# A change to a kernel

A Trainium2 kernel in raw Bass. Each change is traced through the code before it is run; then its result is given, and at the end why.

## The inputs

The reference program's inputs, by name, type and shape:

~~~text
x: float32 [2, 1024, 256]
ctx_1024: float32 [2, 77, 256]
mask_BxS2_bf1: bool [2, 77]
mask_Bx1x1xS2_ik0: int32 [2, 1, 1, 77]
L0_attn_Wq: float32 [256, 256]
L0_attn_Wk: float32 [256, 256]
L0_attn_Wv: float32 [256, 256]
L0_attn_Wo: float32 [256, 256]
L0_attn_W_down_kv: float32 [256, 64]
L0_attn_W_up_k: float32 [64, 256]
L0_attn_W_up_v: float32 [64, 256]
L0_xattn_Wq: float32 [256, 256]
L0_xattn_bq: float32 [256]
L0_xattn_Wk: float32 [256, 256]
L0_xattn_bk: float32 [256]
L0_xattn_Wv: float32 [256, 256]
L0_xattn_bv: float32 [256]
L0_xattn_Wo: float32 [256, 256]
L0_xattn_bo: float32 [256]
L0_ffn_w1: float32 [1024, 256]
L0_ffn_b1: float32 [1024]
L0_ffn_w2: float32 [256, 1024]
L0_ffn_b2: float32 [256]
L1_attn_Wq: float32 [256, 256]
L1_attn_bq: float32 [256]
L1_attn_Wk: float32 [256, 256]
L1_attn_bk: float32 [256]
L1_attn_Wv: float32 [256, 256]
L1_attn_bv: float32 [256]
L1_attn_Wo: float32 [256, 256]
L1_attn_bo: float32 [256]
L1_attn_random_matrix: float32 [16, 64]
L1_xattn_Wq: float32 [256, 256]
L1_xattn_bq: float32 [256]
L1_xattn_Wk: float32 [256, 256]
L1_xattn_bk: float32 [256]
L1_xattn_Wv: float32 [256, 256]
L1_xattn_bv: float32 [256]
L1_xattn_Wo: float32 [256, 256]
L1_xattn_bo: float32 [256]
L1_ffn_Wg: float32 [256, 8]
L1_ffn_bg: float32 [8]
L1_ffn_W1: float32 [8, 256, 1024]
L1_ffn_b1: float32 [8, 1024]
L1_ffn_W2: float32 [8, 1024, 256]
L1_ffn_b2: float32 [8, 256]
~~~

## The kernel

This version passes the check below. Parts that the changes do not touch are left out, as marked.

~~~python
from contextlib import ExitStack
import numpy as np
import concourse.bass as bass
from concourse import mybir
F32 = mybir.dt.float32
BF16 = mybir.dt.bfloat16
U32 = mybir.dt.uint32
I32 = mybir.dt.int32
ALU = mybir.AluOpType
ACT = mybir.ActivationFunctionType
AX = mybir.AxisListType.X
P = 128
B, S, D, H = 2, 1024, 256, 16
HD = D // H
T = B * S
KD = D // P
HP = P // HD
NT = T // P
TPG = 4
NG = NT // TPG
G = TPG * P
QT = S // P
C = 77
# ... lines 24 to 27 left out
E = 8
SLOT_TILES = 2 * NT + E - 1
# ... lines 30 to 41 left out
    def did(self, ins):
        ins.then_inc(self.sem, 1)
        self.n += 1
    def wait(self):
        self.eng.wait_ge(self.sem, self.n)
class Core:
    def __init__(self, nc):
        self.nc, self.block = nc, 0
        self.sems, self.zeroed = [], []
    def sb(self, ctx, name, shape, dt=F32):
        return ctx.enter_context(self.nc.sbuf_tensor(f"{name}_sb", list(shape), dt))
# ... lines 53 to 58 stand in the diff
        for s in self.sems:
            self.nc.gpsimd.sem_clear(s)
        self.sems, self.zeroed = [], self.sems
        self.block += 1
class Incoming:
    def __init__(self, nc, name, copies):
        self.done, self.copies, self.started = nc.alloc_semaphore(name=name), copies, False
    def start(self, eng):
        if not self.started:
            for dst, src in self.copies:
                eng.dma_start(dst, src).then_inc(self.done, 16)
# ... lines 70 to 75 left out
def load_tokens(k, d, ahead):
# ... lines 77 to 79 left out
    with nc.Block() as block:
        @block.sync
        def _(sp):
# ... lines 83 to 86 left out
            sp.dma_start(k.ident[:, :], d["c_ident"]).then_inc(small_in, 16)
            sp.dma_start(k.hmask[:, :], d["c_hmask"]).then_inc(small_in, 16)
            for arriving in ahead:
                arriving.start(sp)
            sp.wait_ge(small_in, 2 * 16)
        @block.vector
        def _(dve):
            for t in range(NT):
                if t % TPG == 0:
                    dve.wait_ge(x_in[t // TPG], 16)
                dve.bn_stats(k.stats[:, t, :], k.x[:, t, :])
    k.stats_known = True
def normalise(k, loads, keep=None, arriving=(), ahead=()):
    nc = k.nc
# ... lines 101 to 106 stand in the diff
        var = k.sb(c, f"var{sid}", [P, NT])
        std = k.sb(c, f"std{sid}", [P, NT])
        std2 = k.sb(c, f"std2{sid}", [P, NT])
        rstd = k.sb(c, f"rstd{sid}", [P, NT])
        if keep is None:
            ring = k.sb(c, f"xn{sid}", [P, 2 * TPG, D])
        def xn(t):
            return ring[:, t % (2 * TPG), :] if keep is None else keep[:, t, 0:D]
        @block.sync
        def _(sp):
            for dst, src in loads:
# ... lines 118 to 124 left out
        def _(dve):
            own = Steps(dve, dve_own)
            if not k.stats_known:
# ... lines 128 to 149 left out
                dve.tensor_scalar(xn(t), k.x[:, t, :], mv[:, t, 0:1], rstd[:, t:t + 1],
                                  ALU.subtract, ALU.mult).then_inc(xn_ready, 1)
        @block.scalar
        def _(act):
            act.wait_ge(var_ready, 1)
            act.activation(std[:, :], var[:, :], ACT.Sqrt).then_inc(std_ready, 1)
            for g in range(NG):
                act.wait_ge(turned, g + 1)
                for kd in range(KD):
                    act.activation(k.xt[:, kd, g * G:(g + 1) * G], k.ps[:, 2 * (g % 2) + kd, :],
# ... lines 160 to 165 stand in the diff
                    pe.wait_ge(xn_ready, g * TPG + j + 1)
                    for kd in range(KD):
                        last = pe.transpose(k.ps[:, 2 * (g % 2) + kd, j * P:(j + 1) * P],
                                            xn(g * TPG + j)[:, kd * P:(kd + 1) * P], k.ident[:, :])
                last.then_inc(turned, 1)
def project_out(k, w, bias, attn, ahead=()):
    nc = k.nc
    k.next_block()
    bias_in, biased = k.sem("bias_in"), k.sem("biased")
    turned, at_done = k.sem("turned"), k.sem("at_done")
    out_ready, added = k.sem("out_ready"), k.sem("added")
    with ExitStack() as c, nc.Block() as block:
# ... lines 178 to 193 left out
        def _(pe):
            def turn(g):
                wait(pe, at_done, KD * (g - 1))
                for j in range(TPG):
                    for kd in range(KD):
                        last = pe.transpose(k.ps[:, 2 * (g % 2) + kd, j * P:(j + 1) * P],
                                            attn[:, g * TPG + j, kd * P:(kd + 1) * P], k.ident[:, :])
# ... lines 201 to 233 left out
        k.stats_known = True
def project_normalise(k, bias, attn, loads, ahead=(), arrived=()):
# ... lines 236 to 247 left out
    with ExitStack() as c, nc.Block() as block:
# ... lines 249 to 255 left out
        def turned_bank(g, kd):
            return 2 * g + kd
# ... lines 258 to 273 left out
        def _(pe):
            for a in arrived:
                a.wait(pe)
            def turn(g):
                wait(pe, at_done, KD * (g - 1))
                for j in range(TPG):
                    for kd in range(KD):
                        last = pe.transpose(k.ps[:, 2 * (g % 2) + kd, j * P:(j + 1) * P],
                                            attn[:, g * TPG + j, kd * P:(kd + 1) * P], k.ident[:, :])
                last.then_inc(turned, 1)
            def turn_normalised(g):
                if g < 2:
# ... lines 286 to 291 stand in the diff
                    else:
                        pe.wait_ge(xn_by_dve, t - FIRST + 1)
                    for kd in range(KD):
                        j = t % TPG
                        last = pe.transpose(k.ps[:, turned_bank(g, kd), j * P:(j + 1) * P],
                                            attn[:, t, kd * P:(kd + 1) * P], k.ident[:, :])
                last.then_inc(xn_turned, 1)
            turn(0)
            for g in range(NG):
                if g + 1 < NG:
                    turn(g + 1)
# ... lines 303 to 314 left out
        def _(act):
            act.activation(warm[:, :], k.ident[0:1, 0:1], ACT.Sqrt).then_inc(table_own, 1)
# ... lines 317 to 325 left out
            def copy_turned(g):
                act.wait_ge(xn_turned, g + 1)
                for kd in range(KD):
                    act.activation(k.xt[:, kd, g * G:(g + 1) * G], k.ps[:, turned_bank(g, kd), :], ACT.Copy).then_inc(xt_done, 1)
# ... lines 330 to 397 left out
        k.stats_known = False
def latent_projections(k, v_heads, fade, fade_in, stacks, later):
    nc = k.nc
    k.next_block()
    wsum_ready, wkv_ready, wkv_done = k.sem("wsum_ready"), k.sem("wkv_ready"), k.sem("wkv_done")
    lat_ready, lat_done = k.sem("lat_ready"), k.sem("lat_done")
    qk_ready, faded, part1_done, rest1_done, part2_done, part3_done = (
        k.sem("qk_ready"), k.sem("faded"), k.sem("part1_done"), k.sem("rest1_done"), k.sem("part2_done"), k.sem("part3_done"))
    v_ready, v_done = k.sem("v_ready"), k.sem("v_done")
    bound_own, largest_ready, largest_turned = k.sem("bound_own"), k.sem("largest_ready"), k.sem("largest_turned")
    SLOTS = PART_SLOTS
    stored, parts = stacks.stored, stacks.parts
    constants = k.sem("constants")
    scale = 1.0 / 16.0
# ... lines 412 to 417 stand in the diff
        wsum = k.sb(c, "wsum", [P, KD, D])
        wkv = k.sb(c, "wkv", [P, KD, L])
        lat = k.sb(c, "lat", [L, T])
        rest = k.sb(c, "rest", [P, 4, G])
        extremes = k.sb(c, "extremes", [P, 2, NP])
        sides = k.sb(c, "sides", [P, 2])
        side_max = k.sb(c, "side_max", [1, 2])
        bound = k.sb(c, "bound", [1, 1])
        @block.tensor
        def _(pe):
# ... lines 428 to 446 left out
            for g in range(NG):
# ... lines 448 to 457 left out
                if g == 0:
                    latent_weights()
                    latent(0)
                pe.wait_ge(lat_done, g + 1)
                for m in range(KD):
                    n = 4 * g + 2 + m
                    wait(pe, faded, 2 * (n - 3))
                    pe.matmul(k.ps[:, 2 + m, :], k.wuk[:, m * P:(m + 1) * P], lat[:, rows],
                              start=True, stop=True).then_inc(qk_ready, 1)
                if g + 1 < NG:
# ... lines 468 to 473 stand in the diff
            last.then_inc(largest_turned, 1)
        @block.vector
        def _(dve):
            own = Steps(dve, bound_own)
            dve.tensor_tensor(wsum[:, :, :], k.w["wk_t"][:, :, :], k.w["wv_t"][:, :, :], ALU.add).then_inc(wsum_ready, 1)
            def apply_fade(e):
                n, version = divmod(e, 2)
                dve.wait_ge(qk_ready, n + 1)
                wait(dve, part3_done, e - 3)
                side = version if is_query(e) else 1 - version
# ... lines 484 to 489 left out
            def subtract_first(e):
                dve.wait_ge(part1_done, e + 1)
                dve.tensor_tensor(rest[:, e % 4, :], rest[:, e % 4, :], parts[:, e % SLOTS, 0, :],
# ... lines 493 to 518 left out
        def _(pool):
            own = Steps(pool, constants)
            own.did(pool.memset(stacks.vh[:, :, :, :, :], 0.0))
            own.did(pool.tensor_copy(stacks.ident_b[:, :], k.ident[:, :]))
# ... lines 523 to 525 left out
            for e in range(NV):
                pool.wait_ge(part2_done, e + 1)
                pool.wait_ge(rest1_done, e + 1)
                pool.tensor_tensor(parts[:, e % SLOTS, 2, :], rest[:, e % 4, :], parts[:, e % SLOTS, 1, :],
                                   ALU.subtract).then_inc(part3_done, 1)
        @block.scalar
        def _(act):
# ... lines 533 to 535 left out
            def first_part(e):
                act.wait_ge(faded, e + 1)
                wait(act, stored[e % SLOTS], 16 * (e // SLOTS))
                act.activation(parts[:, e % SLOTS, 0, :], rest[:, e % 4, :], ACT.Copy).then_inc(part1_done, 1)
            def second_part(e):
                act.wait_ge(rest1_done, e + 1)
                act.activation(parts[:, e % SLOTS, 1, :], rest[:, e % 4, :], ACT.Copy).then_inc(part2_done, 1)
# ... lines 543 to 559 left out
                    copy_values(g * TPG + r - 4)
        @block.sync
        def _(sp):
            for e in range(NV):
                n, version = divmod(e, 2)
                g, s = divmod(n, 4)
                b, half = divmod(g, 2)
                m = s % 2
                scratch = stacks.q_scratch if s < 2 else stacks.k_scratch
                sp.wait_ge(part3_done, e + 1)
                rows = slice(b * D + m * P, b * D + (m + 1) * P)
# ... lines 571 to 580 stand in the diff
HEADS = 4
VW = 32
PART_SLOTS = 6
FADED = 2 * 2 * NG * KD
def parts_stored(eng, stacks, count):
    for x in range(PART_SLOTS):
        eng.wait_ge(stacks.stored[x], 16 * len(range(x, count, PART_SLOTS)))
def load_stacks(eng, stacks, g, piece):
    n, half = divmod(g, 2)
    b, first = divmod(n * HEADS, H)
    rows = slice(b * D + first * HD, b * D + (first + HEADS) * HD)
    q_part, k_part = [(0, 0), (0, 1), (0, 2), (1, 0), (1, 1), (2, 0)][piece]
    dst = slice(piece, 6 * HD, 6)
    if half == 0:
        eng.dma_start(stacks.k[dst, n % 2, :, :, :].rearrange("p v h n -> p v (h n)"),
                      stacks.k_scratch[:, k_part, rows, :].rearrange("v (p h) n -> p v (h n)", h=HEADS)
                      ).then_inc(stacks.arrived[g % 3], 16)
    eng.dma_start(stacks.q[dst, g % 3, :, :, :].rearrange("p v h n -> p v (h n)"),
                  stacks.q_scratch[:, q_part, half, rows, :].rearrange("v (p h) n -> p v (h n)", h=HEADS)
                  ).then_inc(stacks.arrived[g % 3], 16)
def stacks_arrived(eng, stacks, g):
    eng.wait_ge(stacks.arrived[g % 3], 16 * sum(6 if x % 2 else 12 for x in range(g % 3, g + 1, 3)))
def latent_attention(k, v_heads, attn, decay, inner, stacks):
    nc = k.nc
    k.next_block()
    scored, peaked, peaks_split, peaks_turned, peaks_copied, peaks_in = (
        k.sem("scored"), k.sem("peaked"), k.sem("peaks_split"), k.sem("peaks_turned"), k.sem("peaks_copied"), k.sem("peaks_in"))
# ... lines 608 to 611 left out
    GROUPS = 2 * B * H // HEADS
# ... lines 613 to 617 left out
    UNITS = 4 * (HEADS + 1) + 4 * HEADS
    KEY_ORDER = [[4, 0, 5, 1, 6, 2, 7, 3], [0, 4, 1, 5, 2, 6, 3, 7]]
    PV_BANK = 7
    def on_diagonal(i):
        return i % 2 == 1
    def unit_index(g, i, h):
        return g * UNITS + i * HEADS + i // 2 + h
# ... lines 625 to 629 left out
    for g in range(GROUPS):
        if g == 0:
            ring.append((peaks_copied, 1))
        for i in range(QT):
            for h in range(HEADS):
                ring.append((exp_done, unit_index(g, i, h) + 1))
            if i == TURN_STEP and g + 1 < GROUPS:
                ring.append((peaks_copied, g + 2))
# ... lines 638 to 648 left out
    with ExitStack() as c, nc.Block() as block:
# ... lines 650 to 668 left out
        def _(sp):
            def store_peaks(g):
                sp.wait_ge(peaks_copied, g + 1)
                sp.dma_start(stacks.q[ROWS:ROWS + PARTS, g % 3, :, :, :].rearrange("p v h n -> p (v h n)"),
                             peak_rows[:, g % 2, :]).then_inc(peaks_in, 16)
            for g in range(1, 3):
                for piece in range(6):
                    load_stacks(sp, stacks, g, piece)
            store_peaks(0)
            for g in range(1, GROUPS):
                store_peaks(g)
                if g + 2 < GROUPS:
                    sp.wait_ge(key_scored, g * UNITS)
                    if g + 2 == GROUPS // B:
                        parts_stored(sp, stacks, FADED)
                    for piece in range(6):
                        load_stacks(sp, stacks, g + 2, piece)
        @block.tensor
        def _(pe):
            def scores(tile):
                g, x = divmod(tile, TILES)
                h, j = divmod(x, TPG)
                if x == 0:
                    stacks_arrived(pe, stacks, g)
                wait(pe, peaked, tile - 1)
                edge = (g % 2 * TPG + j + 1) * P
                for version in range(2):
                    for half in range(2):
                        lo, hi = max(half * G, 0 if version == 0 else edge), min((half + 1) * G, edge if version == 0 else S)
                        if lo < hi:
                            last = pe.matmul(k.ps[:, 2 * (tile % 2) + half, lo - half * G:hi - half * G],
                                             stacks.q[0:ROWS, g % 3, version, h, j * P:(j + 1) * P],
                                             stacks.k[0:ROWS, g // 2 % 2, version, h, lo:hi], start=True, stop=True)
                last.then_inc(scored, 1)
            def key_product(g, i, h, bank, version, lo, hi, at):
                kt = key_tile(g, i)
                return pe.matmul(k.ps[:, bank, at:at + hi - lo],
# ... lines 706 to 725 left out
            def sum_values(s):
# ... lines 727 to 732 left out
                if on_diagonal(i):
                    pe.wait_ge(selected, s // 2 + 1)
                    lo = block_of(g, i) * P
                    for h in range(HEADS):
                        pe.matmul(k.ps[VW * h:VW * (h + 1), PV_BANK, lo:lo + P], vh[:, n % 2, h, kt, :],
                                  probs_d[:, s // 2 % 2, h, :], start=False, stop=False, skip_group_check=True)
                for h in range(HEADS):
                    last = pe.matmul(k.ps[VW * h:VW * (h + 1), PV_BANK, :], vh[:, n % 2, h, kt, :], probs_of(s)[:, h, :],
                                     start=i == 0, stop=i == QT - 1, skip_group_check=True)
                last.then_inc(summed, 1)
            def turn_peaks(g):
                item = (peaks_copied, g + 1)
                pe.wait_ge(peaks_split, g + 1)
                wait_for_bank(pe, item)
                pe.matmul(k.ps[0:PARTS * 2 * TILES, bank_of(item), 0:P],
                          peak_parts[:, g % 2, :, :, :].rearrange("p r v t -> p (r v t)"),
                          ident_b[:, :], start=True, stop=True).then_inc(peaks_turned, 1)
            def turn_mix(g):
                item = (weighted, g + 1)
                pe.wait_ge(mix_copied, g + 1)
                wait_for_bank(pe, item)
                for j in range(TPG):
                    last = pe.transpose(k.ps[:, bank_of(item), j * P:(j + 1) * P], mix[:, g % 2, j * P:(j + 1) * P], k.ident[:, :])
# ... lines 756 to 761 stand in the diff
                for i in range(QT):
                    if g * QT + i >= 2:
                        sum_values(g * QT + i - 2)
                    for x in range(2):
                        for h in range(2 * x, 2 * x + 2):
                            key_scores(g, i, h)
                        if tile_at(g, i, x) < GROUPS * TILES:
                            scores(tile_at(g, i, x))
                    if i == TURN_STEP and g + 1 < GROUPS:
                        turn_peaks(g + 1)
                    if on_diagonal(i):
                        diagonal_scores(g, i)
                    if i == 3 and g > 0:
                        turn_mix(g - 1)
# ... lines 776 to 781 stand in the diff
            def stage_values(n):
                b, first = divmod(n * HEADS, H)
                wait(pool, summed, (n - 1) * 2 * QT)
                pool.tensor_copy(vh[:, n % 2, :, :, 0:HD], v_heads[:, b * H + first:b * H + first + HEADS, :, :]).then_inc(v_staged, 1)
            def split_peaks(g):
                parts = [peak_parts[:, g % 2, r, :, :] for r in range(PARTS)]
                both = peak[:, g % 2, :].unsqueeze(1).to_broadcast([P, 2, TILES])
                pool.wait_ge(peaked, (g + 1) * TILES)
                wait(pool, peaks_turned, g - 1)
                own.did(pool.tensor_copy(parts[0], both))
                own.wait()
# ... lines 793 to 819 left out
        def _(dve):
            def weight(g):
                b, first = divmod(g // 2 * HEADS, H)
# ... lines 823 to 827 left out
                dve.tensor_tensor(attn[:, t:t + TPG, first * HD:(first + HEADS) * HD].rearrange("p j (h d) -> p j h d", d=HD),
# ... lines 829 to 834 left out
            def highest(tile):
# ... lines 836 to 838 left out
                wait(dve, peaked, tile - 1)
                dve.nop(nofuse=True)
                dve.tensor_tensor_reduce(out=junk[:, tile % 2, :], in0=tile_scores(tile), in1=inner[:, window(tile)],
                                         scale=1.0, scalar=-3.0e38, op0=ALU.mult, op1=ALU.max,
                                         accum_out=peak[:, g % 2, x:x + 1]).then_inc(peaked, 1)
# ... lines 844 to 859 left out
            def clipped_path():
                own = Steps(dve, clip_own)
                def clipped_highest(tile):
# ... lines 863 to 874 left out
                    dve.tensor_reduce(peak[:, g % 2, x:x + 1], junk[:, 0, :], AX, ALU.max).then_inc(peaked, 1)
                    dve.wait_ge(peaked, tile + 1)
# ... lines 877 to 912 left out
            with dve.If(inside > 0):
                dve.nop(nofuse=True).then_inc(released, GROUPS * UNITS)
# ... lines 915 to 918 left out
        def _(act):
# ... lines 920 to 931 left out
            def copy_peaks(g):
                act.wait_ge(peaks_turned, g + 1)
                wait(act, peaks_in, (g - 1) * 16)
                act.activation(peak_rows[:, g % 2, :], k.ps[0:PARTS * 2 * TILES, bank_of((peaks_copied, g + 1)), 0:P],
                               ACT.Copy).then_inc(peaks_copied, 1)
            def copy_mix(g):
                act.wait_ge(summed, (g + 1) * QT)
                wait(act, mix_turned, g - 1)
                act.activation(mix[:, g % 2, :], k.ps[:, PV_BANK, :], ACT.Copy).then_inc(mix_copied, 1)
# ... lines 941 to 954 left out
def context_operands(k, c, d, layer, mask, fill, fill_value):
# ... lines 956 to 958 left out
    o.tiles = [k.sb(c, f"ctx{sid}", [P, KD, B * C]), k.sb(c, f"bq{sid}", [P, KD]), k.sb(c, f"bk{sid}", [P, KD]),
               k.sb(c, f"bv{sid}", [C, D]), k.sb(c, f"mask{sid}", [P, B * C], mask.dtype), k.sb(c, f"fill{sid}", [P, P]),
               k.sb(c, f"keymask{sid}", [C, B], mask.dtype)]
    sources = [d["c_ctx_t"].rearrange("(k p) n -> p k n", p=P), d[f"L{layer}_xattn_bq"], d[f"L{layer}_xattn_bk"],
               d[f"L{layer}_xattn_bv"].partition_broadcast(C), mask.partition_broadcast(P), fill,
# ... lines 964 to 966 left out
def cross_attention(k, attn, wq, wk, wv, operands, later, ternary=None):
# ... lines 968 to 971 left out
    q_ready, q_done = k.sem("q_ready"), k.sem("q_done")
    scored, peaked, peaks_split, peaks_turned, peaks_copied = (
        k.sem("scored"), k.sem("peaked"), k.sem("peaks_split"), k.sem("peaks_turned"), k.sem("peaks_copied"))
    split_own, parts_zeroed = k.sem("split_own"), k.sem("parts_zeroed")
    key_scored, exp_done, mixed, mix_copied = k.sem("key_scored"), k.sem("exp_done"), k.sem("mixed"), k.sem("mix_copied")
    mix_turned, inverted, weighted = k.sem("mix_turned"), k.sem("inverted"), k.sem("weighted")
    summed, scaled, rounded = k.sem("summed"), k.sem("scaled"), k.sem("rounded")
    RG = 4
    PAIR = 2
    SLOTS = KD * PAIR
    UNITS = NG * SLOTS
    VW = 32
    PARTS = 3
    AHEAD = 6
    FIRST = 10
    TAIL_BANKS = [7, 0, 2, 4]
    TOTALS = 2 * NT - 5
    scale = 1.0 / 4.0
    with ExitStack() as c, nc.Block() as block:
        sid = k.block
        ctx_sb, bq_sb, bk_sb, bv_sb, mask_sb, fill_sb, keymask_sb = operands.tiles
        hidden = k.sb(c, f"hidden{sid}", [P, B * C])
        keep = k.sb(c, f"keep{sid}", [P, B * C])
        hidden4 = k.sb(c, f"hidden4{sid}", [P, B, SLOTS, C], BF16)
        fill_b = k.sb(c, f"fillb{sid}", [P, P], BF16)
        key_fill = k.sb(c, f"keyfill{sid}", [C, B])
        parity = k.sb(c, f"parity{sid}", [P, PAIR])
        pick = k.sb(c, f"pick{sid}", [P, SLOTS])
        minus_one = k.sb(c, f"minus_one{sid}", [P, SLOTS, C], BF16)
        ident_b = k.sb(c, f"identb{sid}", [P, P], BF16)
        kt = k.sb(c, f"kt{sid}", [P, KD, B * C])
        kb = k.sb(c, f"kb{sid}", [P, PAIR, KD, B * C])
        va = k.sb(c, f"va{sid}", [C, B, H, VW])
        qt = k.sb(c, f"qt{sid}", [P, KD, T])
        peak = k.sb(c, f"peak{sid}", [P, TPG, RG, SLOTS])
        peak_rest = k.sb(c, f"peakrest{sid}", [P, RG, SLOTS])
        peak_parts = k.sb(c, f"peakparts{sid}", [P, 2, TPG, RG, 32], BF16)
        peak_t = k.sb(c, f"peakt{sid}", [P, T], BF16)
        pt = k.sb(c, f"pt{sid}", [C, 2, RG, G])
        inv = k.sb(c, f"inv{sid}", [P, 2, H])
        mix = k.sb(c, f"mix{sid}", [P, 2, SLOTS, G])
# ... lines 1013 to 1029 left out
        def _(pe):
            for m in range(KD):
                for kd in range(KD):
                    pe.matmul(k.ps[:, m, 0:B * C], wk[:, kd, m * P:(m + 1) * P], ctx_sb[:, kd, :],
                              start=kd == 0, stop=kd == KD - 1)
            for b in range(B):
                for kd in range(KD):
                    last = pe.matmul(k.ps[0:C, 2 + b, 0:D], ctx_sb[:, kd, b * C:(b + 1) * C], wv[:, kd, :],
                                     start=kd == 0, stop=kd == KD - 1)
            last.then_inc(kv_ready, 1)
            def project(n):
                g, m = divmod(n, KD)
                wait(pe, q_done, n if n >= KD * 2 else n - 1)
                if n >= KD * 2:
                    pe.wait_ge(peaks_copied, 1 if n < KD * NG - 1 else 2)
# ... lines 1045 to 1048 left out
            def scores(t, half):
                b, g, i = t // QT, t // TPG, 2 * t + half
                pe.wait_ge(q_done, KD * (g + 1))
                wait(pe, peaked, i - 2 if i < FIRST else i)
                if i == TOTALS and ternary is not None:
                    pe.wait_ge(summed, 3)
                    pe.matmul(k.ps[:, 2 * set_of(t, half), 510:512], ones[:, :], part[:, :], start=True, stop=True)
                for r in range(2 * half, 2 * half + 2):
                    pe.matmul(k.ps[:, 2 * set_of(t, half) + r % 2, 0:SLOTS * C], fill_b[32 * r:32 * r + 3, :],
                              hidden4[32 * r:32 * r + 3, b, :, :].rearrange("p s n -> p (s n)"), start=True, stop=True)
                for kd in range(KD):
                    for r in range(2 * half, 2 * half + 2):
                        rows = slice(32 * r, 32 * r + 32)
                        last = pe.matmul(k.ps[:, 2 * set_of(t, half) + r % 2, kd * PAIR * C:(kd + 1) * PAIR * C],
                                         qt[rows, kd, t * P:(t + 1) * P], kb[rows, :, kd, b * C:(b + 1) * C],
                                         start=False, stop=True, skip_group_check=True)
                last.then_inc(scored, 1)
            def turn_peaks(g):
                pe.wait_ge(peaks_split, TPG * (g + 1))
                if g < 2:
                    pe.wait_ge(q_done, [KD * 2, KD * NG - 1][g])
# ... lines 1070 to 1074 left out
            def key_scores(n):
                g, s = divmod(n, SLOTS)
                b, (kd, j) = g * TPG // QT, divmod(s, PAIR)
                tokens = slice(g * G, (g + 1) * G)
                if n == 0:
                    pe.wait_ge(peaked, FIRST - 1)
                wait(pe, exp_done, 2 * n)
                for r in range(RG):
                    rows = slice(32 * r, 32 * r + 32)
                    pe.matmul(k.ps[0:C, r, :], kb[rows, j, kd, b * C:(b + 1) * C], qt[rows, kd, tokens],
                              start=True, stop=False)
                if s == 0:
                    pe.wait_ge(peaks_copied, g + 1)
                for r in range(RG):
                    rows = slice(32 * r, 32 * r + PARTS * SLOTS)
                    last = pe.matmul(k.ps[0:C, r, :], minus_one[rows, s, :], peak_t[rows, tokens],
# ... lines 1091 to 1093 left out
            def mix_values(n):
                g, s = divmod(n, SLOTS)
# ... lines 1096 to 1098 left out
                if n == 0:
                    pe.wait_ge(q_done, KD * 2)
# ... lines 1101 to 1104 left out
            def turn_mix(t):
                g, q = divmod(t, TPG)
                pe.wait_ge(mix_copied, SLOTS * (g + 1))
                if turn_bank(t) == 7:
                    pe.wait_ge(q_done, KD * NG)
                    wait(pe, weighted, t)
                    pe.wait_ge(peaks_copied, min(NG, (t + 5) // TPG + 1))
                for s in range(SLOTS):
                    kd, j = divmod(s, PAIR)
                    heads = k.ps[:, turn_bank(t), :].rearrange("p (a r j x) -> p a r j x", a=KD, r=RG, j=PAIR)[:, kd, :, j, :]
                    last = pe.transpose(heads, mix[:, g % 2, s, q * P:(q + 1) * P], k.ident[:, :])
                last.then_inc(mix_turned, 1)
            project(0)
            project(1)
            pe.wait_ge(operands_done, 1)
# ... lines 1120 to 1137 stand in the diff
                    project(KD * 2 + n)
                if n > SLOTS:
                    turn_mix(n - SLOTS - 1)
                if n + AHEAD < NT:
# ... lines 1142 to 1149 stand in the diff
            own = Steps(pool, split_own)
            pool.memset(peak_parts[:, :, :, :, :], 0.0).then_inc(parts_zeroed, 1)
            pool.wait_ge(parts_zeroed, 1)
            for t in range(NT):
                g, j = divmod(t, TPG)
                parts = [peak_parts[:, g % 2, j, :, x * SLOTS:(x + 1) * SLOTS] for x in range(PARTS)]
                pool.wait_ge(peaked, 2 * (t + 1))
                wait(pool, peaks_turned, g - 1)
                own.did(pool.tensor_copy(parts[0], peak[:, j, :, :]))
                own.wait()
                own.did(pool.tensor_tensor(peak_rest[:, :, :], peak[:, j, :, :], parts[0], ALU.subtract))
# ... lines 1161 to 1176 left out
        def _(dve):
# ... lines 1178 to 1183 left out
            own.did(dve.tensor_reduce(pick[:, :], k.ident[:, :].rearrange("p (r a n) -> p n r a", r=RG, n=SLOTS)[:, :, :, 0:PARTS],
                                      mybir.AxisListType.XY, ALU.add))
            own.did(dve.tensor_copy(ident_b[:, :], k.ident[:, :]))
# ... lines 1187 to 1191 left out
            own.did(dve.tensor_scalar(minus_one[:, :, :], pick[:, :].unsqueeze(2).to_broadcast([P, SLOTS, C]), -1.0, None, ALU.mult))
            for b in range(B):
                own.did(dve.tensor_copy(hidden4[:, b, :, :], hidden[:, b * C:(b + 1) * C].unsqueeze(1).to_broadcast([P, SLOTS, C])))
            dve.wait_ge(kv_ready, 1)
            for m in range(KD):
                own.did(dve.tensor_scalar(kt[:, m, :], k.ps[:, m, 0:B * C], bk_sb[:, m:m + 1], scale,
                                          ALU.add, ALU.mult))
            own.wait()
            own.did(dve.tensor_tensor(kt[:, :, :], kt[:, :, :], keep[:, :].unsqueeze(1).to_broadcast([P, KD, B * C]), ALU.mult))
# ... lines 1201 to 1203 left out
            for b in range(B):
                own.did(dve.tensor_tensor(va[:, b, :, 0:HD], k.ps[0:C, 2 + b, 0:D].rearrange("p (h d) -> p h d", d=HD),
# ... lines 1206 to 1208 left out
            def highest(t, half):
# ... lines 1210 to 1213 left out
                bank = 2 * set_of(t, half)
                if n == TOTALS and ternary is not None:
                    own.did(dve.tensor_scalar(mean[:, :], k.ps[:, bank, 510:512], 1.0 / (F * D), 1e-5, ALU.mult, ALU.max))
                dve.tensor_reduce(peak[:, t % TPG, 2 * half:2 * half + 2, :],
                                  k.ps[:, bank:bank + 2, 0:SLOTS * C].rearrange("p r (s n) -> p r s n", n=C),
                                  AX, ALU.max).then_inc(peaked, 1)
# ... lines 1220 to 1226 left out
            for t in range(AHEAD + 1):
                for half in range(2):
                    highest(t, half)
            for n in range(1, UNITS):
                if n + AHEAD < NT:
                    highest(n + AHEAD, 0)
                if n > SLOTS:
                    weight(n - SLOTS - 1)
                if n + AHEAD < NT:
                    highest(n + AHEAD, 1)
# ... lines 1237 to 1241 left out
            for t in range(UNITS - SLOTS - 1, NT):
                weight(t)
        @block.scalar
        def _(act):
            def copy_q(n):
                g, m = divmod(n, KD)
                act.wait_ge(q_ready, n + 1)
                act.activation(qt[:, m, g * G:(g + 1) * G], k.ps[:, q_bank(n), :], ACT.Identity,
                               bias=bq_sb[:, m:m + 1]).then_inc(q_done, 1)
            def copy_peaks(g):
                act.wait_ge(peaks_turned, g + 1)
                act.activation(peak_t[:, g * G:(g + 1) * G], k.ps[:, 7, :], ACT.Copy).then_inc(peaks_copied, 1)
            def exponential(n, half):
                b, h = n // SLOTS * TPG // QT, 2 * n + half
# ... lines 1256 to 1258 left out
                act.activation(pt[:, n % 2, 2 * half:2 * half + 2, :], k.ps[0:C, 2 * half:2 * half + 2, :], ACT.Exp,
                               bias=key_fill[:, b:b + 1]).then_inc(exp_done, 1)
            def copy_mix(n):
                g, s = divmod(n, SLOTS)
# ... lines 1263 to 1271 left out
            for n in range(1, UNITS):
# ... lines 1273 to 1276 left out
                if n % SLOTS == 2 and n + 2 < UNITS:
                    copy_peaks(n // SLOTS + 1)
# ... lines 1279 to 1285 left out
            copy_mix(UNITS - 1)
class Ternary:
    pass
def ternary_ffn(k, w1q, w2q, winv, b1, b2):
# ... lines 1290 to 1293 left out
    squared, rms_ready, scaled = k.sem("squared"), k.sem("rms_ready"), k.sem("scaled")
# ... lines 1295 to 1302 left out
    with ExitStack() as c, nc.Block() as block:
# ... lines 1304 to 1354 left out
        def _(dve):
            own = Steps(dve, own_sem)
            if not k.stats_known:
# ... lines 1358 to 1373 left out
            dve.wait_ge(rms_ready, 1)
# ... lines 1375 to 1395 left out
            dve.wait_ge(rms_ready, 2)
# ... lines 1397 to 1416 left out
        def _(pool):
            own = Steps(pool, pool_own)
            pool.memset(rounding[:, :], ROUND).then_inc(constants, 1)
            pool.tensor_copy(identb[:, :], k.ident[:, :]).then_inc(constants, 1)
# ... lines 1421 to 1436 left out
        def _(act):
# ... lines 1438 to 1440 left out
            for t in range(0, NT, 2):
                act.activation(y[:, t, :], k.x[:, t, :], ACT.Identity, bias=shift[:, t:t + 1],
                               scale=rstd[:, t:t + 1]).then_inc(even_y, 1)
                if t == 2:
                    act.wait_ge(squared, 1)
                    act.activation(std, var, ACT.Sqrt).then_inc(rms_ready, 1)
# ... lines 1447 to 1461 left out
            act.activation(std, var, ACT.Sqrt).then_inc(rms_ready, 1)
# ... lines 1463 to 1477 left out
        def _(pe):
# ... lines 1479 to 1484 left out
            pe.wait_ge(constants, 2)
            turn_x(0)
            for t in range(NT):
                pe.wait_ge(xqt_done, t + 1)
                wait(pe, pre_ready, t - 1)
                for n in range(NF):
                    for kd in range(KD):
                        last = pe.matmul(k.ps[:, 2 + 2 * (t % 2) + n, :], xqt[:, t % 2, kd, :],
                                         w1q[:, kd, n * 512:(n + 1) * 512], start=kd == 0, stop=kd == KD - 1)
                last.then_inc(up_ready, 1)
# ... lines 1495 to 1500 stand in the diff
                for f in range(FT):
                    last = pe.transpose(psb[:, 2 + t % 2, f * P:(f + 1) * P], hq[:, t % 2, f * P:(f + 1) * P], identb[:, :])
                last.then_inc(h_turned, 1)
            turn_h(0)
            turn_h(1)
            for t in range(NT):
                pe.wait_ge(hqt_done, t + 1)
                wait(pe, added, t - 1)
                for f in range(FT):
                    last = pe.matmul(k.ps[:, 6 + t % 2, 0:D], hqt[:, t % 2, f, :], w2q[:, f, :],
# ... lines 1511 to 1514 left out
    k.stats_known = False
# ... lines 1516 to 1520 left out
def feature_attention(k, attn, wq, wk, wv, operands):
# ... lines 1522 to 1524 left out
    proj_ready, proj_done = k.sem("proj_ready"), k.sem("proj_done")
# ... lines 1526 to 1533 left out
    PAIR = 2
    FLOOR = 1e-6 * 256.0
    KU = NT
    QU = NG * TPG
    LATE = TPG + 3
    TAIL_BANKS = [7, 0, 2, 4]
    with ExitStack() as c, nc.Block() as block:
# ... lines 1541 to 1550 left out
        kvt = k.sb(c, "l_kvt", [P, B, KD, PAIR * M])
        kv = k.sb(c, "l_kv", [P, B, KD, RG, PAIR * VW])
# ... lines 1553 to 1558 left out
        def _(pe):
            def project(n, w):
                g, m = divmod(n % (KD * NG), KD)
                wait(pe, proj_done, n - 1)
# ... lines 1563 to 1572 left out
            def key_features(t):
                g, j = divmod(t, TPG)
                if j == 0:
                    pe.wait_ge(proj_done, KD * (g + 1))
# ... lines 1577 to 1610 left out
            def query_features(n):
                g, u = divmod(n - KU, TPG)
                kd, half = divmod(u, 2)
                if u == 0:
                    pe.wait_ge(proj_done, KD * (NG + g + 1))
# ... lines 1616 to 1632 left out
            def turn_mix(t):
# ... lines 1634 to 1637 left out
                for u in range(TPG):
                    last = pe.transpose(k.ps[:, turn_bank(t), u * P:(u + 1) * P], mix[:, g % 2, u, q * P:(q + 1) * P], k.ident[:, :])
                last.then_inc(mix_turned, 1)
            for n in range(KU, KU + QU + LATE):
                i = n - KU
                if i < QU:
                    query_features(n)
                    g, u = divmod(i, TPG)
                    if u < KD and g + 1 < NG:
                        project(KD * (NG + g + 1) + u, wq)
                if i < 2:
                    key_value(NT - 2 + i)
                if i == 1:
                    pe.wait_ge(kv_copied, B)
                    for b in range(B):
                        for kd in range(KD):
                            last = pe.transpose(k.ps[:, 6, (b * KD + kd) * P:(b * KD + kd + 1) * P], kvt[:, b, kd, :], k.ident[:, :])
                    last.then_inc(kv_turned, 1)
# ... lines 1656 to 1661 stand in the diff
            def copy_proj(n):
                g, m = divmod(n, KD)
                act.wait_ge(proj_ready, n + 1)
                wait(act, x_ready, TPG * (g - 1))
                bias = bk_sb if g < NG else bq_sb
                act.activation(pj[:, g % 2, m, :], k.ps[:, 4 + m, :], ACT.Identity, bias=bias[:, m:m + 1]).then_inc(proj_done, 1)
            def exponential(n):
                act.wait_ge(x_ready, n + 1)
                wait(act, feat_done, n - 2)
                act.activation(low[:, n % 3, :], k.ps[:, 2 * (n % 2):2 * (n % 2) + 2, :].rearrange("p a n -> p (a n)"),
# ... lines 1672 to 1681 left out
            for n in range(KU + QU + 2):
                if n < KU + QU:
# ... lines 1684 to 1687 left out
                    elif n >= KU and j < KD and g + 1 < 2 * NG:
# ... lines 1689 to 1692 left out
        def _(dve):
# ... lines 1694 to 1726 left out
            def spread_kv():
                dve.wait_ge(kv_turned, 1)
                src = k.ps[:, 6, :].rearrange("p (b k r n) -> p b k r n", b=B, k=KD, n=VW)
# ... lines 1730 to 1746 left out
            for n in range(KU + QU + 1):
                if n < KU + QU:
# ... lines 1749 to 1758 left out
            for t in range(QU - LATE + 1, NT):
                weight(t)
def route_and_experts(k, r, xn, scratch, out):
# ... lines 1762 to 1784 left out
    with ExitStack() as c, nc.Block() as block:
# ... lines 1786 to 1842 left out
        def _(sp):
# ... lines 1844 to 1848 left out
            for n in range(2 * NG):
                g, choice = divmod(n, 2)
                wait(sp, added, (n - TPG + 1) * TPG)
                first = SLOT_TILES * P + choice * T + g * G
                sp.dma_start(rows[:, n % TPG, :, :], scratch.y[first:first + G, :].rearrange("(t p) n -> p t n", p=P)
# ... lines 1854 to 1884 left out
        def _(pe):
# ... lines 1886 to 1892 left out
            for j in range(TPG):
                last = pe.transpose(k.ps[:, 1, j * P:(j + 1) * P], gates[:, j * P:(j + 1) * P], k.ident[:, :])
# ... lines 1895 to 1898 left out
                      start=True, stop=False, skip_group_check=True)
            pe.wait_ge(scanned, 1)
            pe.matmul(k.ps[:, 7, 0:NT * E], ones_b[:, :], counts[:, 4, HEAD - 1:HEAD + NT - 1, :].rearrange("p t e -> p (t e)"),
                      start=False, stop=True, skip_group_check=True)
            pe.matmul(k.ps[:, 7, NT * E:(NT + 1) * E], ones_b[:, :], counts[:, 4, HEAD + NT - 1, :],
                      start=True, stop=True, skip_group_check=True).then_inc(counted, 1)
            pe.wait_ge(marks_done, 1)
            pe.wait_ge(lanes_done, 1)
            for n in range(N):
                pe.wait_ge(hot_lanes, n + 1)
# ... lines 1909 to 1914 stand in the diff
                pe.wait_ge(x_in[u], (i + s // BODY + 1) * 16)
                wait(pe, x_copied, n)
                for kd in range(KD):
                    last = pe.transpose(k.ps[:, 7, (u * KD + kd) * P:(u * KD + kd + 1) * P],
                                        xs[:, u, kd * P:(kd + 1) * P], k.ident[:, :])
                last.then_inc(x_turned, 1)
            def up(i, s):
                n = i * BODY + s
                u = s % 2
                pe.wait_ge(x_copied, n + 1)
                pe.wait_ge(chosen, 2 * n + 2)
                for f in range(FT):
                    if f % HALF == 0:
                        wait(pe, h_done, 2 * (n - 2) + f // HALF + 1)
                    for kd in range(KD):
                        last = pe.matmul(k.ps[:, 2 * u + f // HALF, (f % HALF) * P:(f % HALF + 1) * P],
                                         w1[:, u, kd, f * P:(f + 1) * P], xst[:, u, kd, :], start=kd == 0, stop=kd == KD - 1)
                    if f % HALF == HALF - 1:
                        last.then_inc(pre_ready, 1)
# ... lines 1934 to 1936 left out
                wait(pe, y_copied, n)
                pe.nop(nofuse=True)
                e = pe.value_load(r.owner[0:1, bass.ds(n, 1)], min_val=0, max_val=E - 1)
                for f in range(FT):
                    last = pe.matmul(k.ps[:, 6, s * D:(s + 1) * D], ht[:, s, f, :],
                                     r.w2[:, bass.ds(e, 1), f, :].rearrange("p a n -> p (a n)"), start=f == 0, stop=f == FT - 1)
                last.then_inc(y_ready, 1)
            def step(i, s):
                if exists(i, s + 1):
                    up(i, s + 1)
                if exists(i, s + 2):
# ... lines 1948 to 1955 stand in the diff
        @block.scalar
        def _(act):
            act.wait_ge(gated, 1)
            act.activation(gates[:, :], k.ps[:, 0, :], ACT.Copy).then_inc(logits_copied, 1)
            act.wait_ge(exp_ready, 1)
            act.activation(prob[:, :, :].rearrange("p t e -> p (t e)"), logit[:, :, :].rearrange("p t e -> p (t e)"),
                           ACT.Exp).then_inc(exp_done, 1)
            act.wait_ge(hot_tiles, 1)
            act.activation(marks[:, :, 1, :], hot_tile[:, :, :], ACT.Copy, scale=r.idle[:, 0:1]).then_inc(lanes_done, 1)
            def copy_x(i, s):
# ... lines 1966 to 1986 left out
            act.activation(r.warm[:, :], k.ident[0:1, 0:1], ACT.Gelu_apprx_tanh).then_inc(table_own, 1)
# ... lines 1988 to 1997 left out
        def _(dve):
# ... lines 1999 to 2042 left out
            first = firsts[:, 3, 4:4 + E]
            then(dve.scalar_tensor_tensor(out=place[:, :, :], in0=first.unsqueeze(1).to_broadcast([P, NT, E]), scalar=float(P),
# ... lines 2045 to 2066 left out
            then(dve.tensor_tensor(owned[:, :, :], r.iota[:, 0:SLOT_TILES].unsqueeze(2).to_broadcast([P, SLOT_TILES, E]),
                                   first.unsqueeze(1).to_broadcast([P, SLOT_TILES, E]), ALU.is_ge))
# ... lines 2069 to 2133 left out
def program(nc, d, out):
    with ExitStack() as ctx:
# ... lines 2136 to 2142 left out
        k.ident = k.sb(ctx, "ident", [P, P])
        k.hmask = k.sb(ctx, "hmask", [P, HP])
        k.ps = ctx.enter_context(nc.psum_tensor("banks", [P, 8, 512], F32))
        k.stats, k.stats_known = k.sb(ctx, "stats", [P, NT, 6]), False
        with ExitStack() as c:
            stacks = Stacks()
            stacks.q_scratch = nc.dram_tensor("q_parts", (2, 3, 2, B * D, G), BF16).ap()
            stacks.k_scratch = nc.dram_tensor("k_parts", (2, 3, B * D, S), BF16).ap()
            stacks.q = k.sb(c, "q_stack", [P, 3, 2, HEADS, G], BF16)
            stacks.k = k.sb(c, "k_stack", [P, 2, 2, HEADS, S], BF16)
            stacks.arrived = [nc.alloc_semaphore(name=f"stacks{slot}") for slot in range(3)]
            stacks.stored = [nc.alloc_semaphore(name=f"stored{x}") for x in range(PART_SLOTS)]
# ... lines 2155 to 2170 left out
            v_heads = k.sb(c, "v_heads", [P, B * H, QT, HD])
# ... lines 2172 to 2219 left out
            r.before = k.sb(c, "before", [P, P])
# ... lines 2221 to 2243 left out
    for _ in range(3):
# ... lines 2245 to 2252 left out
def layout(inputs):
# ... lines 2254 to 2259 left out
    a["c_ctx_t"] = np.ascontiguousarray(np.asarray(inputs["ctx_1024"]).reshape(B * C, D).T)
    a["c_mask0"] = np.ascontiguousarray(inputs["mask_BxS2_bf1"]).view(np.uint8).reshape(B * C)
    a["c_mask1"] = np.ascontiguousarray(inputs["mask_Bx1x1xS2_ik0"]).reshape(B * C)
    for n in ("0", "1"):
        a["c_keymask" + n] = np.ascontiguousarray(a["c_mask" + n].reshape(B, C).T)
# ... lines 2265 to 2283 left out
def kernel(**inputs):
# ... lines 2285 to 2290 left out
    out = nc.dram_tensor("out_0", (B, S, D), F32, kind="ExternalOutput").ap()
# ... lines 2292 to 2294 left out
~~~

## The check

Each version is built for the chip and then run in the instruction-level simulator with its race detector on. The run must end, and the outputs must be finite and agree with the reference within bounds. A version can fail by a data race, a semaphore race, a deadlock, NaN or inf, wrong values, a read of memory that it has not written, or a refusal by the build. The simulator fills memory that was never written with NaN and refuses most reads of bytes that still belong to an earlier tile.

## Change 1, to the kernel above

~~~diff
--- before.py
+++ after.py
@@ -53,6 +53,9 @@
     def sem(self, name):
         self.sems.append(self.nc.alloc_semaphore(name=f"b{self.block}_{name}"))
         return self.sems[-1]
+    def spin(self, pe, bank, times):
+        for _ in range(times):
+            pe.matmul(self.ps[:, bank, 0:P], self.ident[:, :], self.ident[:, :], start=True, stop=True)
     def next_block(self):
         for s in self.zeroed:
             self.nc.release_semaphore(s)
@@ -101,6 +104,7 @@
     k.next_block()
     dve_own, var_ready, std_ready = k.sem("dve_own"), k.sem("var_ready"), k.sem("std_ready")
     xn_ready, turned, xt_done, loaded = k.sem("xn_ready"), k.sem("turned"), k.sem("xt_done"), k.sem("loaded")
+    spins = 7 if k.stats_known else 16
     with ExitStack() as c, nc.Block() as block:
         sid = k.block
         mv = k.sb(c, f"mv{sid}", [P, NT, 2])
@@ -160,6 +164,7 @@
                                    ACT.Copy).then_inc(xt_done, 1)
         @block.tensor
         def _(pe):
+            k.spin(pe, 4, spins)
             for g in range(NG):
                 wait(pe, xt_done, KD * (g - 1))
                 for j in range(TPG):
@@ -286,6 +291,8 @@
                     pe.wait_ge(at_done, KD * (3 + g))
                 else:
                     pe.wait_ge(added, NT)
+                    if g == 2:
+                        k.spin(pe, turned_bank(g, 0), 9)
                 for t in range(g * TPG, (g + 1) * TPG):
                     if t in ACT_TILES:
                         pe.wait_ge(xn_by_act, ACT_TILES.index(t) + 1)
@@ -412,6 +419,8 @@
     NP = NG * 2 * KD
     NV = 2 * NP
     assert NV == FADED
+    HALVES_KNOWN = 2 * (4 + KD + 1)
+    FIRST_LOAD = FADED // B
     def is_query(e):
         return e // 2 % 4 < KD
     with ExitStack() as c, nc.Block() as block:
@@ -468,6 +477,7 @@
                     latent(g + 1)
             for m in range(KD):
                 values(NG - 1, m)
+            k.spin(pe, 7, 9)
             pe.wait_ge(largest_ready, 1)
             for side in range(2):
                 last = pe.transpose(k.ps[0:1, 7, side * P:(side + 1) * P], sides[:, side:side + 1], k.ident[:, :])
@@ -571,10 +581,10 @@
                 sp.dma_start(scratch[version, :, half, rows, :].rearrange("c p n -> p c n") if s < 2 else
                              scratch[version, :, rows, half * G:(half + 1) * G].rearrange("c p n -> p c n"),
                              parts[:, e % SLOTS, :, :]).then_inc(stored[e % SLOTS], 16)
-                if e == 19:
-                    parts_stored(sp, stacks, FADED // B)
-                if 20 <= e < 26:
-                    load_stacks(sp, stacks, 0, e - 20)
+                if e == FIRST_LOAD:
+                    parts_stored(sp, stacks, HALVES_KNOWN)
+                if e >= FIRST_LOAD and (e - FIRST_LOAD) % 2 == 0 and (e - FIRST_LOAD) // 2 < 6:
+                    load_stacks(sp, stacks, 0, (e - FIRST_LOAD) // 2)
             later.wait(sp)
 class Stacks:
     pass
@@ -756,6 +766,7 @@
                 last.then_inc(mix_turned, 1)
             for tile in range(TILES + LEAD):
                 scores(tile)
+                k.spin(pe, PV_BANK, 2)
                 if tile == TILES + 1:
                     turn_peaks(0)
             for g in range(GROUPS):
@@ -776,6 +787,7 @@
             for s in range(GROUPS * QT - 2, GROUPS * QT):
                 sum_values(s)
             turn_mix(GROUPS - 1)
+            k.spin(pe, PV_BANK, 13)
         @block.gpsimd
         def _(pool):
             own = Steps(pool, split_own)
@@ -1120,18 +1132,30 @@
             for t in range(AHEAD - 1):
                 for half in range(2):
                     scores(t, half)
+                    if t >= KD:
+                        pe.wait_ge(q_done, KD + 1)
+                        k.spin(pe, 6, 3)
                 if t < KD:
                     project(t + KD)
             for half in range(2):
                 scores(AHEAD - 1, half)
+                k.spin(pe, 6, 3)
             turn_peaks(0)
             key_scores(0)
             project(KD * 2)
-            for half in range(2):
-                scores(AHEAD, half)
+            scores(AHEAD, 0)
+            k.spin(pe, 6, 4)
+            scores(AHEAD, 1)
             for n in range(1, UNITS):
+                if n + AHEAD > NT:
+                    pe.wait_ge(peaked, 2 * NT)
+                    k.spin(pe, 5, 3)
                 key_scores(n)
                 mix_values(n - 1)
+                if n == SLOTS:
+                    pe.wait_ge(q_done, KD * NG)
+                    pe.wait_ge(peaks_copied, 2)
+                    k.spin(pe, 7, 4)
                 if n + AHEAD < NT:
                     scores(n + AHEAD, 0)
                 if n <= KD * 2 - 1:
@@ -1142,8 +1166,11 @@
                     scores(n + AHEAD, 1)
                 if n % SLOTS == 2 and n + 2 < UNITS:
                     turn_peaks(n // SLOTS + 1)
+            pe.wait_ge(peaked, 2 * NT)
+            k.spin(pe, 5, 4)
             mix_values(UNITS - 1)
             for t in range(UNITS - SLOTS - 1, NT):
+                k.spin(pe, 5, 2)
                 turn_mix(t)
         @block.gpsimd
         def _(pool):
@@ -1495,6 +1522,8 @@
                 if t + 1 < NT:
                     turn_x(t + 1)
             pe.wait_ge(pre_ready, NT)
+            pe.wait_ge(rms_ready, 2)
+            k.spin(pe, 0, 9)
             def turn_h(t):
                 pe.wait_ge(hq_ready, t + 1)
                 wait(pe, hqt_done, t - 1)
@@ -1656,6 +1685,9 @@
                 if 2 <= i < QU + 2:
                     mix_values(n - 2)
                 if i >= LATE:
+                    if i >= QU + 2:
+                        pe.wait_ge(proj_done, 2 * KD * NG)
+                        k.spin(pe, 5, 3)
                     turn_mix(i - LATE)
         @block.scalar
         def _(act):
@@ -1909,6 +1941,7 @@
                 last = pe.matmul(k.ps[:, 2, 0:2 * SLOT_TILES], hot_lane[:, n, :], marks[:, n, :, :].rearrange("p v s -> p (v s)"),
                                  start=n == 0, stop=n == N - 1)
             last.then_inc(inverted, 1)
+            k.spin(pe, 3, 10)
             def turn_x(i, s):
                 n = i * BODY + s
                 u = s % 2
@@ -1948,8 +1981,8 @@
                     turn_x(i, s + 2)
                 down(i, s)
             turn_x(0, 0)
+            up(0, 0)
             turn_x(0, 1)
-            up(0, 0)
             r.w2_in.wait(pe)
             pe.wait_ge(owners_known, 1)
             bodies(pe, step)
~~~

### Trace

1. Hunks in order.
- `Core.spin`: `times` fp32 matmuls of `ident` by `ident` into columns 0:128 of one bank, `start=True, stop=True`, no increment.
- `normalise`: 7 or 16 spins in bank 4 at the head of the PE stream.
- `project_normalise`: 9 spins in `turned_bank(2, 0)` = 4 after `added`.
- `latent_projections`: constants `HALVES_KNOWN` and `FIRST_LOAD`; 9 spins in bank 7 before `largest_ready`; `load_stacks` for group 0 is issued earlier and spaced.
- `latent_attention`: 2 spins per leading tile and 13 at the end, bank 7.
- `cross_attention`: spins in banks 6, 5 and 7, with extra waits on `q_done`, `peaked` and `peaks_copied`.
- `ternary_ffn`: `rms_ready` 2, then 9 spins in bank 0.
- `feature_attention`: `proj_done` 16, then spins in bank 5.
- `route_and_experts`: 10 spins in bank 3; `up(0, 0)` moves before `turn_x(0, 1)`.

2. The spin operands. `self.ident` is SBUF [128, 128] F32 and `self.ps[:, bank, 0:P]` is 512 bytes within one 2 KiB bank, so the matmul is legal. `ident` is written in `load_tokens`, where `sp.wait_ge(small_in, 2 * 16)` covers both DMAs on that semaphore. No printed line rewrites it. Each spin is its own group. The Trainium skill states under PSUM that a first matmul clears the written bits of the whole bank in its quadrants, so each spin has to be checked against an accumulation open in its bank and against a reader.

3. `normalise`. The printed PSUM users are `k.ps[:, 2 * (g % 2) + kd, ...]`, banks 0 to 3. Bank 4 has no reader in this block.

4. `project_normalise`, g = 2. The spin follows `pe.wait_ge(added, NT)`. The transposes that already went into bank 4 had that wait plus waits on the normalised tiles. Does the release of bank 4 depend on the latter? They concern `attn` data; the bank is released by the additions that read the projection, which is `added`. The later transposes follow in PE order, and `copy_turned` waits for `xn_turned` 3.

5. The earlier loads. KD = 2, NG = 4, so FADED = 32, NV = 32, FIRST_LOAD = 16, HALVES_KNOWN = 2 * (4 + 2 + 1) = 14. Group 0 reads rows 0:64 of b = 0: `q_scratch[:, q_part, 0, rows, :]` and `k_scratch[:, k_part, rows, :]` over all of S.
The writers: query m = 0, half 0 is n = 0 (e = 0, 1). Key m = 0, half 0 is n = 2 (e = 4, 5). Key m = 0, half 1 is g = 1, s = 2, n = 6 (e = 12, 13). The last is e = 13, so 14 stores are exactly enough.
Stores 14 and 15 are m = 1, rows 128:256; from 16 on rows start at 256. None overlaps the reads.

6. Can the count be met by the wrong store? At e = 16, `stored[2]` has e = 2, 8, 14 issued and the wait is 16 * 2 = 32. The Trainium skill's DMA page warns that two DMAs in flight on one semaphore can fill a count early. Here `first_part(14)` has `wait(act, stored[e % SLOTS], 16 * (e // SLOTS))` = 32, and SP issues store 14 only after `part3_done` 15. Stores 2 and 8 are therefore complete before 14 starts. The same holds for slots 3 (9, 15) and 4 (10, 16). Slots 0 and 1 wait 48 for e = 12 and 13, with 18 and 19 unissued; slot 5 waits 32 with only 5 and 11 issued.
The loads fire at e = 16, 18, 20, 22, 24, 26: pieces 0 to 5, all below 32. Each piece gives two DMAs, so `arrived[0]` reaches 12 * 16, as `stacks_arrived` expects for g = 0. Destination rows `slice(piece, 6 * HD, 6)` are disjoint.

7. `latent_projections`, bank 7. Might the spin overtake a copy of values out of bank 7? The value and latent banks are in left-out lines. The printed transposes into bank 7 waited only on `largest_ready`, which concerns the extremes, so it is not a visible release for a value bank. The printed key output uses 2 + m. No conflict is shown; the bank assignment of `values` stays unseen.

8. `latent_attention`, bank 7. The leading spins precede every `sum_values`. The first `sum_values` has `start=i == 0`, clearing the bits for each quadrant, so spin results do not leak into the sums. The final 13 follow `turn_mix(GROUPS - 1)`, whose `mix_copied` wait means ACT has read PV_BANK for the last time.

9. `cross_attention`, bank 6 early. `project(n)` for n < 4 waits `q_done` n - 1, so two banks alternate. Early scores have three sets in flight (`peaked` i - 2), banks 0 to 5, so projections have 6 and 7. The spins at t = 2 and 3 wait `q_done` 3, which covers projections 0, 1 and 2 but not 3. Is projection 3 in bank 6? `q_bank` is left out; an even-to-6 mapping makes 3 exactly sufficient. From t = 4, `scores` itself waits `q_done` 4. No hang: projection 2 is issued at t = 0.
Projections from 4 on wait for `peaks_copied`, which is a read of bank 7, so they sit in bank 7 and leave bank 6 free until `mix_values(0)`.

10. Bank 7 at n = 4. Projections 5, 6, 7 are issued at n = 1, 2, 3; `project(7)` already waited `peaks_copied` 2. `q_done` 8 needs only ACT's copy of projection 7. The key scores of unit 4 and mix of unit 3 are issued before the new wait, so ACT's work up to there has its inputs. The first `turn_mix` is at n = 5 and no `weight` reads bank 7 earlier.

11. Bank 5 late. `n + AHEAD > NT` holds for n = 11 to 15. The last `scores(15, 1)` is issued at n = 9, giving `peaked` 32; DVE's `weight(4)` before it needs `turn_mix(4)`, also issued at n = 9. The wait ends. `TAIL_BANKS` is [7, 0, 2, 4], without 5.

12. `ternary_ffn`, bank 0. PE has passed `xqt_done` NT, so turned x has been copied. Could `rms_ready` 2 depend on a later PE instruction? The next is `turn_h(0)`, which waits `hq_ready`, while DVE waits `rms_ready` 2 within its own stream; no printed edge goes from `turn_h` back to the root. Later banks are 2, 3, 6 and 7.

13. `feature_attention`. i = 18 to 22 run the spin. `proj_done` 16 covers every `copy_proj` from banks 4 and 5; the last projections are issued by i = 9. Tail transposes avoid 5.

14. Route. Bank 2 holds the inverted table, 0, 1 and 7 the earlier printed results; bank 3 first appears in `up` with u = 1, later in PE order. For the swap, `up(0, 0)` waits `x_copied` 1 and `chosen` 2. `turn_x(0, 1)` already waited `x_copied` 1. Could `chosen` 2 need x tile 1? Its producer is left out. In `step`, `up(i, s + 1)` precedes `turn_x(i, s + 2)`, so the new prologue follows the steady order. `xst` and PSUM slots differ by u, so no overwrite arises.

15. Weighing. No printed line gives a certain fault. The riskiest new access is the group 0 load at e = 16, closed by `parts_stored(sp, stacks, HALVES_KNOWN)` with 14 against last needed store 13. Residual risks are the unseen `q_bank`, the value banks and the producer of `chosen`. The forecast is a pass.

Verdict before the run: it passes the check (chance of passing: 80 in 100).

### Result

The version passed the check.

## Why change 1 passed

A near version failed with a data race:

~~~text
PsumBankConflict: PSUM bank conflict (core 0): DVE READ(banks) and the earlier PE WRITE(banks) both use PSUM bank 4, partitions 0-31, and nothing orders them: the earlier instruction is PE instruction #3018 and engine DVE is only synchronized with PE instructions through #3014.
Prior Instruction I-18298 :  PE Matmult out=[dt.float32@banks_set+2368:[[4096, 128], [1, 128]]] in=[dt.float32@ident_sb_set:[[128, 128], [1, 128]], dt.float32@ident_sb_set:[[128, 128], [1, 128]]] start_tensor_calc=True stop_tensor_calc=True tile_size=(128, 128) tile_position=(0, 0) 
[cut]
~~~

From that version to this one:

~~~diff
--- before.py
+++ after.py
@@ -54,7 +54,7 @@
         self.sems.append(self.nc.alloc_semaphore(name=f"b{self.block}_{name}"))
         return self.sems[-1]
-    def spin(self, pe, bank, times, first=0):
+    def spin(self, pe, bank, times):
         for _ in range(times):
-            pe.matmul(self.ps[:, bank, first:first + P], self.ident[:, :], self.ident[:, :], start=True, stop=True)
+            pe.matmul(self.ps[:, bank, 0:P], self.ident[:, :], self.ident[:, :], start=True, stop=True)
     def next_block(self):
         for s in self.zeroed:
@@ -999,5 +999,4 @@
     TAIL_BANKS = [7, 0, 2, 4]
     TOTALS = 2 * NT - 5
-    FREE = SLOTS * C + 12
     scale = 1.0 / 4.0
     with ExitStack() as c, nc.Block() as block:
@@ -1145,9 +1144,17 @@
             key_scores(0)
             project(KD * 2)
-            for half in range(2):
-                scores(AHEAD, half)
+            scores(AHEAD, 0)
+            k.spin(pe, 6, 4)
+            scores(AHEAD, 1)
             for n in range(1, UNITS):
+                if n + AHEAD > NT:
+                    pe.wait_ge(peaked, 2 * NT)
+                    k.spin(pe, 5, 3)
                 key_scores(n)
                 mix_values(n - 1)
+                if n == SLOTS:
+                    pe.wait_ge(q_done, KD * NG)
+                    pe.wait_ge(peaks_copied, 2)
+                    k.spin(pe, 7, 4)
                 if n + AHEAD < NT:
                     scores(n + AHEAD, 0)
@@ -1157,9 +1164,5 @@
                     turn_mix(n - SLOTS - 1)
                 if n + AHEAD < NT:
-                    if n >= SLOTS:
-                        k.spin(pe, 4, 4 if n == SLOTS else 2, FREE)
                     scores(n + AHEAD, 1)
-                elif n + 1 < UNITS:
-                    k.spin(pe, 4, 3, FREE)
                 if n % SLOTS == 2 and n + 2 < UNITS:
                     turn_peaks(n // SLOTS + 1)
~~~

The easiest place to break was `cross_attention`, where padding matmuls run between two score halves while DVE reduces the half just issued.

`highest` reads `k.ps[:, bank:bank + 2, 0:SLOTS * C]`. The near version put its spins in bank 4 from column `FREE` = 4 * 77 + 12 = 320, clear of the 308 score columns. The message's offset 2368 is 4 * 512 + 320, so its write is such a spin. DVE was ordered only through #3014, and the write is #3018. Four instructions past the ordered one fits `4 if n == SLOTS`, likely issued right after `scores(n + AHEAD, 0)`, with DVE in the matching `highest`.

The deciding rule is in the message and in the Trainium skill's PSUM page: two engines in one bank and quadrant conflict even at disjoint columns.

In `cross_attention` this version puts no spin in bank 4. Between the halves of `scores(AHEAD, ...)` it spins in bank 6. At `n == SLOTS` it uses bank 7 after `pe.wait_ge(q_done, KD * NG)` and `pe.wait_ge(peaks_copied, 2)`. It spins in bank 5 only after `pe.wait_ge(peaked, 2 * NT)`: all 32 score halves have been read, and `TAIL_BANKS` omits 5.

The trace in hindsight. The forecast was right. Steps 9 to 11 decided it: they test banks 6, 7 and 5 against their readers, and their counts (`q_done` 3 and 8, `peaked` 32, last score half issued at n = 9) recount correctly. Step 15 ranks the group 0 load as riskiest; its count of 14 stores holds, but the near run failed at the `cross_attention` spins instead. Step 9 rested on a guessed `q_bank`, step 4 on left-out additions, step 7 on unseen value banks, step 14 on the unseen producer of `chosen`. The pass settles these for the simulator only; on a chip, not run.

To carry over. When filler matmuls are added to PSUM, check the whole bank and its quadrants against every other engine's reads still pending there; unused columns give no shelter, so look for a wait on the last reader or a bank without one.
